# A change to a kernel

A Trainium2 kernel in raw Bass. Each change is traced through the code before it is run; then its result is given, and at the end why.

## The inputs

From the reference program:

~~~python
kernel_name = 'mk_seq_postln_d1_jaxref_r8_28b925'
_drawn_inputs = setup_inputs
def setup_inputs(seed: int=0):
    np.random.seed(seed)
    _w = jnp.asarray
    def _L0_attn_setup():
        import math
        import jax, jax.numpy as jnp
        import numpy as np
        B, T, C, H = (8, 128, 128, 16)
        HD = C // H
        key = jax.random.key(seed)
        ks = jax.random.split(key, 7)
        return {'x': jax.random.normal(ks[0], (B, T, C), dtype=jnp.float32), 'Wattn': jax.random.normal(ks[1], (C, 3 * C), dtype=jnp.float32) * 0.02, 'battn': jax.random.normal(ks[2], (3 * C,), dtype=jnp.float32) * 0.02, 'Wproj': jax.random.normal(ks[3], (C, C), dtype=jnp.float32) * 0.02, 'bproj': jax.random.normal(ks[4], (C,), dtype=jnp.float32) * 0.02, 'embk': jax.random.normal(ks[5], (T, HD), dtype=jnp.float32) * 0.02, 'embv': jax.random.normal(ks[6], (T, HD), dtype=jnp.float32) * 0.02}
    _L0_attn_in = _L0_attn_setup()
    def _L0_ffn_setup():
        import jax, jax.numpy as jnp
        import numpy as np
        B, S, H, I, E_ROUTED, TOP_K = (8, 256, 128, 256, 8, 2)
        def _expert(x, Wg, Wu, Wd):
            return jax.nn.silu(x @ Wg.T) * (x @ Wu.T) @ Wd.T
        key = jax.random.key(seed)
        ks = jax.random.split(key, 9)
        s = 0.02
        return {'x': jax.random.normal(ks[0], (B, S, H), dtype=jnp.float32), 'Wg_s': jax.random.normal(ks[1], (I, H), dtype=jnp.float32) * s, 'Wu_s': jax.random.normal(ks[2], (I, H), dtype=jnp.float32) * s, 'Wd_s': jax.random.normal(ks[3], (H, I), dtype=jnp.float32) * s, 'Wg': jax.random.normal(ks[4], (E_ROUTED, I, H), dtype=jnp.float32) * s, 'Wu': jax.random.normal(ks[5], (E_ROUTED, I, H), dtype=jnp.float32) * s, 'Wd': jax.random.normal(ks[6], (E_ROUTED, H, I), dtype=jnp.float32) * s, 'Wr': jax.random.normal(ks[7], (E_ROUTED, H), dtype=jnp.float32) * s, 'rb': jnp.zeros((E_ROUTED,), dtype=jnp.float32)}
    _L0_ffn_in = _L0_ffn_setup()
    _d = {'L0_attn_x': _L0_attn_in['x'], 'L0_attn_Wattn': _L0_attn_in['Wattn'], 'L0_attn_battn': _L0_attn_in['battn'], 'L0_attn_Wproj': _L0_attn_in['Wproj'], 'L0_attn_bproj': _L0_attn_in['bproj'], 'L0_attn_embk': _L0_attn_in['embk'], 'L0_attn_embv': _L0_attn_in['embv'], 'L0_ffn_Wg_s': _L0_ffn_in['Wg_s'], 'L0_ffn_Wu_s': _L0_ffn_in['Wu_s'], 'L0_ffn_Wd_s': _L0_ffn_in['Wd_s'], 'L0_ffn_Wg': _L0_ffn_in['Wg'], 'L0_ffn_Wu': _L0_ffn_in['Wu'], 'L0_ffn_Wd': _L0_ffn_in['Wd'], 'L0_ffn_Wr': _L0_ffn_in['Wr'], 'L0_ffn_rb': _L0_ffn_in['rb']}
    _x0 = _d['L0_attn_x']
    _d['L0_attn_x'] = jax.random.normal(jax.random.fold_in(jax.random.key(seed), 1), (16, 256, 128), dtype=_x0.dtype)
    del _x0
    return _d
def setup_inputs(seed=0):
    import zlib
    import numpy as np
    out = dict(_drawn_inputs(seed))
    spreads = {'L0_ffn_rb': (0.0, 0.8)}
    factors = {'L0_attn_Wattn': 7.242,
     'L0_attn_battn': 8.0,
     'L0_attn_Wproj': 6.179,
     'L0_attn_bproj': 2.747,
     'L0_attn_embk': 8.0,
     'L0_attn_embv': 8.0,
     'L0_ffn_Wg_s': 6.703,
     'L0_ffn_Wu_s': 6.509,
     'L0_ffn_Wd_s': 6.449,
     'L0_ffn_Wg': 8.0,
     'L0_ffn_Wu': 8.0,
     'L0_ffn_Wd': 8.0,
     'L0_ffn_Wr': 8.0}
    for name, (base, spread) in spreads.items():
        noise = np.random.default_rng([zlib.crc32(name.encode()), seed]).standard_normal(out[name].shape)
        drawn = base * np.exp(spread * noise) if base else spread * noise
        out[name] = jnp.asarray(drawn.astype(out[name].dtype))
    for name, factor in factors.items():
        out[name] = (out[name] * factor).astype(out[name].dtype)
    return out
~~~

## The kernel

This version passes the check below. Parts that the changes do not touch are left out, as marked.

~~~python
from contextlib import ExitStack
from types import SimpleNamespace
import concourse.bass as bass
from concourse import mybir
ALU = mybir.AluOpType
ACT = mybir.ActivationFunctionType
AX = mybir.AxisListType
F32 = mybir.dt.float32
F16 = mybir.dt.float16
BF16 = mybir.dt.bfloat16
P = 128
EPS = 1e-5
def attention_and_experts(nc, x, xT, Wqkv, bqk, bv, Wp, bp, ekrows, evrows, Wup, Wdn, WrT, rb,
                          ident_in, m8_in, mh_in, sel8_in, causal_in, tri_in, out):
    B, T, C = x.shape
    H = 16
    D = C // H
    REL = T - P
    G = T // 8
    PAIRS = G // 2
    SCALE = 1.0 / float(D) ** 0.5
    E1 = Wup.shape[2]
    E = E1 - 1
    I = Wup.shape[3]
    TILES = B * T // P
    assert C == P and T == 2 * P and D == 8 and I == 2 * P and REL == P
    outer = ExitStack()
    with outer:
        def sem(name):
            return outer.enter_context(nc.semaphore(name))
        def keep(name, shape, dt):
            return outer.enter_context(nc.sbuf_tensor(name, shape, dt))
        R = keep("R", [P, TILES, C], F32)
# ... lines 34 to 39 left out
        rb_bc = keep("rb_bc", [P, E], F32)
        ident = keep("ident", [P, P], F32)
        tri = keep("tri", [P, E, E], F32)
        z2 = keep("z2", [P, H, 8, 16], F32)
        yT1 = keep("yT1", [P, T], F32)
        yT2 = keep("yT2", [P, T], F32)
        den = keep("den", [P, T], F32)
        ysum = keep("ysum", [P, T], F32)
        rden = keep("rden", [P, T], F32)
        yT = keep("yT", [P, T], F32)
        xpb = keep("xpb", [P, 2, C], F32)
        rt = keep("rt", [P, 2, C], F32)
        lnst = keep("lnst", [P, 2, 6], F32)
        lnmv = keep("lnmv", [P, 2, 2], F32)
        lntmp = keep("lntmp", [P, 4, 2], F32)
        wp = keep("wp", [P, C], F32)
        y1d = [nc.dram_tensor(f"y1d{i}", [H, 2 * D, T], F32, kind="Internal").ap() for i in range(2)]
        y2d = [nc.dram_tensor(f"y2d{i}", [H, D, T], F32, kind="Internal").ap() for i in range(2)]
        y_spill = sem("y_spill")
        moe_weights_in = sem("moe_weights_in")
        w_split = sem("w_split")
        const_in = sem("const_in")
        att = ExitStack()
        with att:
            def sb(name, shape, dt):
                return att.enter_context(nc.sbuf_tensor(name, shape, dt))
# ... lines 66 to 76 left out
            ESW = T + 8
# ... lines 78 to 92 left out
            WB = [P * (g // (G // 2) + 1) for g in range(G)]
            PB = [sum(WB[:g]) for g in range(G)]
# ... lines 95 to 98 left out
            S = [att.enter_context(nc.psum_tensor(f"S{i}", [P, 512], F32)) for i in range(4)]
            TB = [att.enter_context(nc.psum_tensor(f"TB{i}", [P, 512], F32)) for i in range(3)]
            XB = att.enter_context(nc.psum_tensor("XB", [P, 512], F32))
            qd = [nc.dram_tensor(f"qd{i}", [2, D, H, T], F16, kind="Internal").ap() for i in range(2)]
# ... lines 103 to 120 left out
            score_ready = sem("score_ready")
            max_done = sem("max_done")
            exp_done = sem("exp_done")
            tr_ready = sem("tr_ready")
            tr_out_a = sem("tr_out_a")
            tr_out_v = sem("tr_out_v")
            y_ready = sem("y_ready")
            y_out_a = sem("y_out_a")
            y_out_v = sem("y_out_v")
            y_back = sem("y_back")
            ysum_done = sem("ysum_done")
            rden_done = sem("rden_done")
            qbdl_done = sem("qbdl_done")
            st_done = sem("st_done")
            ln_chain = sem("ln_chain")
            x1_done = sem("x1_done")
            xturn_ready = sem("xturn_ready")
            xh_done = sem("xh_done")
            xl_done = sem("xl_done")
            wup_in = sem("wup_in")
            yT_done = sem("yT_done")
            xpb_done = sem("xpb_done")
            proj_ready = sem("proj_ready")
            r_done = sem("r_done")
            ORDER = [15, 14, 13, 12, 11, 10, 1, 0, 9, 8, 3, 2, 7, 6, 5, 4]
            assert sorted(ORDER) == list(range(PAIRS))
            def bank(o, par):
                return S[(o + 2 * par) % 4]
            GROUPS = [(28, 1), (28, 0), (24, 1), (24, 0), (20, 1), (20, 0), (0, 0), (16, 1), (16, 0), (4, 0), (12, 0),
                      (8, 0)]
            SLOT = [3, 4, 5, 6, 7, 8, 9, 11, 12, 13, 15, None]
            NG = len(GROUPS)
            PT1_LAST = 7
            BY_ACT = [1, 3, 5, 6, 8, 10, 11]
            BY_DVE = [k for k in range(NG) if k not in BY_ACT]
            Y_ACT = [0, 2, 4]
            Y_DVE = [1, 3, 5]
            PIECES = 4
            GP = G // PIECES
            Y_SPILLS = 4 + 16
            def count(k, ks):
                return sum(1 for j in ks if j <= k)
            def y_out_wait(eng, n, k):
                if k in Y_ACT:
                    eng.wait_ge(y_out_a, n * len(Y_ACT) + count(k, Y_ACT))
                else:
                    eng.wait_ge(y_out_v, n * len(Y_DVE) + count(k, Y_DVE))
            def group_out_wait(eng, n, k):
                if k in BY_ACT:
                    eng.wait_ge(tr_out_a, n * len(BY_ACT) + count(k, BY_ACT))
                else:
                    eng.wait_ge(tr_out_v, n * len(BY_DVE) + count(k, BY_DVE))
            block = att.enter_context(nc.Block())
            @block.sync
            def _(sp):
                def load_xT(m, par):
                    sp.dma_start(xTb[par][:, :], xT[:, bass.ds(m * T, T)]).then_inc(xT_in[par], 16)
                def load_xb(n):
                    sp.dma_start(xb[:, :, :], x[bass.ds(n, 1), :, :].rearrange(
                        "o (i p) c -> p (o i) c", p=P)).then_inc(xb_in, 16)
                def spill_q(m, par):
                    sp.wait_ge(qlo_done, m + 1)
                    for a in range(2):
                        sp.dma_start(qd[par][a].rearrange("d h t -> h d t"), qs[:, a, :]).then_inc(q_spill, 16)
                def spread_q(m, par):
                    sp.wait_ge(q_spill, m * 32 + 32)
                    if not (isinstance(m, int) and m == 0):
                        sp.wait_ge(q2_done, m)
                    for a in range(2):
                        src = qd[par][a].rearrange("d h t -> d (h t)")
                        sp.dma_start(q2rep[64 * a:64 * a + 64, :, :].rearrange("p h t -> p (h t)"),
                                     src.unsqueeze(0).broadcast_to([8, D, H * T])).then_inc(q2rep_in, 16)
                def spill_y1(n, par):
                    y_out_wait(sp, n, 0)
                    y_out_wait(sp, n, 1)
                    for hq in range(4):
                        sp.dma_start(y1d[par].rearrange("(j q) r t -> q r j t", q=4)[hq],
                                     z1[32 * hq:32 * hq + 2 * D, :, :]).then_inc(y_spill, 16)
                def spill_y2(n, par, half, rs):
                    if half == 0:
                        y_out_wait(sp, n, Y_ACT[-1])
                        y_out_wait(sp, n, Y_DVE[-1])
                    for r in rs:
                        row, tt = 64 * half + D * r, 7 - r
                        at = P * half + 16 * tt
                        sp.dma_start(y2d[par].rearrange("h d t -> d h t")[:, :, at:at + 16],
                                     z2[row:row + D, :, tt, :]).then_inc(y_spill, 16)
                def back_y(n, par):
                    sp.wait_ge(y_spill, (n + 1) * (16 * Y_SPILLS))
                    sp.wait_ge(yT_done, n + 1)
                    for dst, src in ((yT1, y1d[par][:, 0:D, :]), (den, y1d[par][:, D:2 * D, :]), (yT2, y2d[par])):
                        sp.dma_start(dst[:, :], src).then_inc(y_back, 16)
                def step(n, par, first=False, last=False):
                    if not last:
                        if not first:
                            sp.wait_ge(v_ready, n)
                        load_xT(n + 1, 1 - par)
                    if not first:
                        spill_y2(n - 1, 1 - par, 0, range(8))
                    if not last:
                        spill_q(n + 1, 1 - par)
                    if not first:
                        spill_y2(n - 1, 1 - par, 1, range(4))
                    if not last:
                        spread_q(n + 1, 1 - par)
                    if not first:
                        spill_y2(n - 1, 1 - par, 1, range(4, 8))
                        back_y(n - 1, 1 - par)
                        sp.wait_ge(xpb_done, n)
                    load_xb(n)
                    spill_y1(n, par)
# ... lines 232 to 235 left out
                for dst, src in ((mh, mh_in), (m8, m8_in), (ek32, ekrows), (sel8, sel8_in), (causal, causal_in),
                                 (ident, ident_in)):
                    sp.dma_start(dst[:, :], src).then_inc(const_in, 16)
                spill_q(0, 0)
# ... lines 240 to 246 left out
            def _(pool):
# ... lines 248 to 250 left out
                pool.dma_start(evw[:, :, :, :, :].rearrange("p b j r d -> p (b j r d)"), evrows).then_inc(late_in, 16)
                pool.dma_start(wp[:, :], Wp).then_inc(late_in, 16)
                pool.dma_start(wup32, Wup[:, 0, :, :]).then_inc(wup_in, 16)
                pool.dma_start(wr32[:, :], WrT).then_inc(moe_weights_in, 16)
# ... lines 255 to 258 left out
                def mask_q_lo(m, par):
                    pool.wait_ge(qlo_done, m + 1)
                    nc.gpsimd.tensor_tensor(qbd[par][:, 1, :, :].rearrange("p g (h t) -> p g h t", h=H),
                                            qs[:, 1, :].rearrange("p (g t) -> p g t", t=8).unsqueeze(2)
                                            .broadcast_to([P, G, H, 8]),
                                            mh[:, :].rearrange("p (h t) -> p h t", h=H).unsqueeze(1)
                                            .broadcast_to([P, G, H, 8]), ALU.mult).then_inc(qbdl_done, 1)
                def residual(n):
                    pool.wait_ge(xb_in, n * 16 + 16)
                    pool.wait_ge(r_done, n + 1)
                    nc.gpsimd.tensor_tensor(xpb[:, :, :], xb[:, :, :], bp_bc[:, :].unsqueeze(1).broadcast_to([P, 2, C]),
                                            ALU.add).then_inc(xpb_done, 1)
                mask_q_lo(1, 1)
# ... lines 272 to 295 left out
            def _(pe):
                def project_qk(m, par, halfm):
                    pe.wait_ge(xT_in[par], halfm * 16 + 16)
                    if not (isinstance(m, int) and m < 2):
                        pe.wait_ge(xl_done, m - 1)
                    nc.tensor.matmul(XB[:, 0:T], wqkv[:, 0:C], xTb[par][:, :], start=True, stop=True)
                    nc.tensor.matmul(XB[:, T:2 * T], wqkv[:, C:2 * C], xTb[par][:, :], start=True,
                                     stop=True).then_inc(qk_ready, 1)
                def project_v(m, par):
                    pe.wait_ge(kf_done, m + 1)
                    nc.tensor.matmul(XB[:, 0:C], xTb[par][:, 0:P], wqkv[:, 2 * C:3 * C], start=True, stop=True)
                    nc.tensor.matmul(XB[:, C:2 * C], xTb[par][:, P:T], wqkv[:, 2 * C:3 * C], start=True,
                                     stop=True).then_inc(v_ready, 1)
                def project_out(n, m):
                    pe.wait_ge(yT_done, n + 2)
                    pe.wait_ge(v_done, m)
                    pe.wait_ge(xl_done, n + 1)
                    nc.tensor.matmul(XB[:, 0:C], yT[:, 0:P], wp[:, :], start=True, stop=True)
                    nc.tensor.matmul(XB[:, C:2 * C], yT[:, P:T], wp[:, :], start=True,
                                     stop=True).then_inc(proj_ready, 1)
                def turn_rows(n):
                    pe.wait_ge(x1_done, n + 1)
                    for i in range(2):
                        last = nc.tensor.transpose(XB[:, P * i:P * i + P], rt[:, i, :], ident[:, :])
                    last.then_inc(xturn_ready, 1)
                def scores(n, par, o, first):
# ... lines 322 to 341 left out
                    last.then_inc(score_ready, 1)
                def turn(n, k):
                    g0, blk = GROUPS[k]
                    done = 1 + max(ORDER.index(g0 // 2), ORDER.index(g0 // 2 + 1))
                    pe.wait_ge(exp_done, n * PAIRS + done)
                    if k >= 3:
                        group_out_wait(pe, n, k - 3)
                    for i in range(4):
                        at = PB[g0 + i] + P * blk
                        last = nc.tensor.transpose(TB[k % 3][:, P * i:P * i + P], prob[:, at:at + P],
                                                   ident[:, :])
                    last.then_inc(tr_ready, 1)
                def content(n, par, k, blk):
                    group_out_wait(pe, n, PT1_LAST)
                    if blk == 0:
                        group_out_wait(pe, n, BY_ACT[-1])
                        group_out_wait(pe, n, BY_DVE[-1])
                    src = (pt1 if blk else pt0)[:, :].rearrange("p (g h t) -> p g h t", h=H, t=8)
                    for jj in range(2):
                        for hq in range(4):
                            h = 4 * (2 * k + jj) + hq
                            o = bank(k, par)[32 * hq:32 * hq + 32, T * jj + P * blk:T * jj + T]
                            last = nc.tensor.matmul(o, v1[par][:, blk, h, :], src[:, :, h, :],
                                                    start=(jj == 0 and blk == 1), stop=(blk == 0),
                                                    skip_group_check=True, tile_position=(0, 32 * hq))
                    if blk == 0:
                        last.then_inc(y_ready, 1)
                def relative(n, par, loads):
                    if isinstance(n, int) and n == 0:
                        pe.wait_ge(late_in, LATE)
                    p0 = pt0[:, :].rearrange("p (b tt a h t) -> p b tt a h t", b=2, a=2, h=H, t=8)
                    p1 = pt1[:, :].rearrange("p (tt a h t) -> p tt a h t", a=2, h=H, t=8)
                    for k in loads:
                        if k >= 4:
                            y_out_wait(pe, n, k - 4)
                        for jj in range(4):
                            j = 4 * (k - 2) + jj
                            for half, blk in ((0, 0), (1, 0), (1, 1)):
                                lhs = evw[:, 1 - (half - blk), 15 - j, :, :].rearrange("p r d -> p (r d)")
                                src = p1[:, :, j // 8, :, j % 8] if blk else p0[:, half, :, j // 8, :, j % 8]
                                last = nc.tensor.matmul(bank(k, par)[64 * half:64 * half + 64, P * jj:P * jj + P], lhs, src,
                                                        start=(jj == 0 and blk == 0), stop=(half == blk),
                                                        skip_group_check=True, tile_position=(0, 64 * half))
                        last.then_inc(y_ready, 1)
                def step(n, par, halfm, first=False, last=False):
                    pe.wait_ge(qbd_done, n + 1)
                    pe.wait_ge(qbdl_done, n + 1)
                    pe.wait_ge(klo_done, n + 1)
                    pe.wait_ge(q2_done, n + 1)
                    pe.wait_ge(v_done, n + 1)
                    for o in range(PAIRS):
                        scores(n, par, o, first)
                        if o == 2 and not last:
                            project_qk(n + 1, 1 - par, halfm)
                        for k in range(NG):
                            if SLOT[k] == o:
                                turn(n, k)
                    content(n, par, 0, 1)
                    turn(n, NG - 1)
                    content(n, par, 1, 1)
                    if not last:
                        project_v(n + 1, 1 - par)
                    content(n, par, 0, 0)
                    content(n, par, 1, 0)
                    if not first:
                        project_out(n - 1, n + 1 if last else n + 2)
                    relative(n, par, range(2, 6))
                    if not first:
                        turn_rows(n - 1)
                pe.wait_ge(early_in, 48)
                project_qk(0, 0, 0)
                project_v(0, 0)
                pe.wait_ge(const_in, CONSTS)
                pe.wait_ge(ek_ready, 2)
                pe.wait_ge(zeroed, ZEROS)
                step(0, 0, 0, first=True)
                with pe.Fori(0, B // 2 - 1, 1) as i:
                    step(i * 2 + 1, 1, i + 1)
                    step(i * 2 + 2, 0, i + 1)
                step(B - 1, 1, 0, last=True)
            @block.scalar
            def _(act):
                def split_hi(m, par):
                    act.wait_ge(qk_ready, m + 1)
                    if not (isinstance(m, int) and m == 0):
                        act.wait_ge(qbd_done, m)
                        act.wait_ge(q_spill, m * 32)
                    nc.scalar.activation(qs[:, 0, :], XB[:, 0:T], ACT.Identity, bias=bqk_col[:, 0:1])
                    nc.scalar.activation(khi[par][:, :], XB[:, T:2 * T], ACT.Identity, bias=bks_col[:, 0:1],
                                         scale=SCALE).then_inc(hi_done, 1)
                def exps(n, par, o):
                    j = ORDER[o]
                    act.wait_ge(max_done, n * PAIRS + o + 1)
                    W2 = 16 * (j + 1)
                    for a in range(2):
                        g = 2 * j + a
                        last = nc.scalar.activation(prob[:, PB[g]:PB[g] + W2], bank(o, par)[:, 256 * a:256 * a + W2],
                                                    ACT.Exp, bias=nmax[:, g:g + 1])
                    last.then_inc(exp_done, 1)
                def turned(n, k):
                    g0, blk = GROUPS[k]
                    act.wait_ge(tr_ready, n * NG + k + 1)
                    dst = pt1[:, P * (g0 - G // 2):P * (g0 - G // 2) + 512] if blk else pt0[:, P * g0:P * g0 + 512]
                    nc.scalar.activation(dst, TB[k % 3][:, :], ACT.Copy).then_inc(tr_out_a, 1)
                def step(n, par, first=False, last=False):
                    for o in range(PAIRS):
                        exps(n, par, o)
                        if o == 2 and not last:
                            split_hi(n + 1, 1 - par)
                        for k in BY_ACT:
                            if SLOT[k] == o:
                                turned(n, k)
                    turned(n, NG - 1)
                    if not first:
                        act.wait_ge(y_spill, n * (16 * Y_SPILLS))
                    for k in Y_ACT:
                        act.wait_ge(y_ready, n * 6 + k + 1)
                        if k == 0:
                            nc.scalar.activation(z1[:, 0:2, :], bank(0, par)[:, :], ACT.Copy).then_inc(y_out_a, 1)
                        else:
                            j0 = 4 * (k - 2)
                            nc.scalar.activation(z2[:, :, :, j0:j0 + 4].rearrange("p h t j -> p j t h"),
                                                 bank(k, par)[:, :].rearrange("p (j t h) -> p j t h", j=4, t=8),
                                                 ACT.Copy).then_inc(y_out_a, 1)
                    if not first:
                        rows_hi(n - 1)
                def rows_hi(n):
                    act.wait_ge(xturn_ready, n + 1)
                    nc.scalar.activation(xTh[:, bass.ds(n * T, T)], XB[:, 0:T], ACT.Copy).then_inc(xh_done, 1)
                act.wait_ge(early_in, 48)
                act.wait_ge(bks_ready, 1)
                split_hi(0, 0)
                act.wait_ge(zeroed, ZEROS)
                step(0, 0, first=True)
                with act.Fori(0, B // 2 - 1, 1) as i:
                    step(i * 2 + 1, 1)
                    step(i * 2 + 2, 0)
                step(B - 1, 1, last=True)
            @block.vector
            def _(dve):
                def split_lo(m, par):
                    dve.wait_ge(hi_done, m + 1)
                    if not (isinstance(m, int) and m == 0):
                        dve.wait_ge(qbdl_done, m)
                    nc.vector.scalar_tensor_tensor(out=qs[:, 1, :], in0=XB[:, 0:T], scalar=bqk_col[:, 0:1],
                                                   in1=qs[:, 0, :], op0=ALU.add, op1=ALU.subtract).then_inc(qlo_done, 1)
                    if not (isinstance(m, int) and m == 0):
                        dve.wait_ge(klo_done, m)
                    nc.vector.tensor_scalar(kf[:, :], XB[:, T:2 * T], bqk_col[:, 1:2], SCALE, ALU.add,
                                            ALU.mult).then_inc(kf_done, 1)
                    dve.wait_ge(kf_done, m + 1)
                    nc.vector.tensor_tensor(klo[par][:, :], kf[:, :], khi[par][:, :],
                                            ALU.subtract).then_inc(klo_done, 1)
                def take_v(m, par):
                    dve.wait_ge(v_ready, m + 1)
                    nc.vector.tensor_tensor(v1[par][:, :, :, 0:D],
                                            XB[:, 0:2 * C].rearrange("p (b h d) -> p b h d", b=2, h=H),
                                            bv_bc[:, :].rearrange("p (h d) -> p h d", h=H).unsqueeze(1)
                                            .broadcast_to([P, 2, H, D]), ALU.add).then_inc(v_done, 1)
                def mask_q2(m, par, p):
                    dve.wait_ge(q2rep_in, (m + 1) * 32)
                    ins = nc.vector.tensor_tensor(q2[par][:, p * GP:p * GP + GP, :].rearrange("p g (h t) -> p g h t", h=H),
                                            q2rep[:, :, 8 * p * GP:8 * (p + 1) * GP].rearrange("p h (g t) -> p g h t", t=8),
                                            m8[:, :].rearrange("p (h t) -> p h t", h=H).unsqueeze(1)
                                            .broadcast_to([P, GP, H, 8]), ALU.mult)
                    if p == PIECES - 1:
                        ins.then_inc(q2_done, 1)
                def mask_q(m, par, p):
                    ins = nc.vector.tensor_tensor(qbd[par][:, 0, p * GP:p * GP + GP, :].rearrange("p g (h t) -> p g h t", h=H),
                                            qs[:, 0, 8 * p * GP:8 * (p + 1) * GP].rearrange("p (g t) -> p g t", t=8)
                                            .unsqueeze(2).broadcast_to([P, GP, H, 8]),
                                            mh[:, :].rearrange("p (h t) -> p h t", h=H).unsqueeze(1)
                                            .broadcast_to([P, GP, H, 8]), ALU.mult)
                    if p == PIECES - 1:
                        ins.then_inc(qbd_done, 1)
                def maxima(n, par, o):
                    j = ORDER[o]
                    W2 = 16 * (j + 1)
                    dve.wait_ge(score_ready, n * PAIRS + o + 1)
                    nc.vector.tensor_reduce(nmax[:, 2 * j:2 * j + 2],
                                            bank(o, par)[:, :].rearrange("p (a w) -> p a w", a=2)[:, :, 0:W2],
                                            AX.X, ALU.max, negate=True).then_inc(max_done, 1)
                def turned(n, k):
                    g0, blk = GROUPS[k]
                    dve.wait_ge(tr_ready, n * NG + k + 1)
                    dst = pt1[:, P * (g0 - G // 2):P * (g0 - G // 2) + 512] if blk else pt0[:, P * g0:P * g0 + 512]
                    nc.vector.tensor_copy(dst, TB[k % 3][:, :]).then_inc(tr_out_v, 1)
                def invert(n, half):
                    dve.wait_ge(y_back, n * 48 + 48)
                    nc.vector.reciprocal(rden[:, P * half:P * half + P], den[:, P * half:P * half + P]).then_inc(rden_done, 1)
                def normalise(n):
                    nc.vector.tensor_tensor(ysum[:, :], yT1[:, :], yT2[:, :], ALU.add).then_inc(ysum_done, 1)
                    dve.wait_ge(ysum_done, n + 1)
                    dve.wait_ge(rden_done, n * 2 + 2)
                    nc.vector.tensor_tensor(yT[:, :], ysum[:, :], rden[:, :], ALU.mult).then_inc(yT_done, 1)
                def residual(n):
                    dve.wait_ge(proj_ready, n + 1)
                    dve.wait_ge(xpb_done, n + 1)
                    nc.vector.tensor_tensor(rt[:, :, :], XB[:, 0:2 * C].rearrange("p (i c) -> p i c", i=2),
                                            xpb[:, :, :], ALU.add).then_inc(r_done, 1)
                def layer_norm(n):
                    dve.wait_ge(r_done, n + 2)
                    for stage in range(LN_STAGES):
                        normalise_rows(nc, dve, ln_chain, n * LN_STEPS(2), rt, 2, lnst, lnmv, lntmp, stage)
                    for i in range(2):
                        last = nc.vector.tensor_scalar(rt[:, i, :], rt[:, i, :], lnmv[:, i, 0:1], lntmp[:, 1, i:i + 1],
                                                       ALU.subtract, ALU.mult)
                    last.then_inc(x1_done, 1)
                def keep_rows(n):
                    dve.wait_ge(x1_done, n + 1)
                    dve.wait_ge(w_split, 4)
                    nc.vector.tensor_copy(R[:, bass.ds(n * 2, 2), :], rt[:, :, :]).then_inc(st_done, 1)
                def rows_lo(n):
                    dve.wait_ge(xh_done, n + 1)
                    nc.vector.tensor_tensor(xTl[:, bass.ds(n * T, T)], XB[:, 0:T], xTh[:, bass.ds(n * T, T)],
                                            ALU.subtract).then_inc(xl_done, 1)
                def take_y(n, par, k):
                    dve.wait_ge(y_ready, n * 6 + k + 1)
                    if k == 1:
                        nc.vector.tensor_copy(z1[:, 2:4, :], bank(1, par)[:, :].rearrange("p (j t) -> p j t", j=2)).then_inc(y_out_v, 1)
                    else:
                        j0 = 4 * (k - 2)
                        nc.vector.tensor_copy(z2[:, :, :, j0:j0 + 4].rearrange("p h t j -> p j t h"),
                                              bank(k, par)[:, :].rearrange("p (j t h) -> p j t h", j=4, t=8)).then_inc(y_out_v, 1)
                def step(n, par, first=False, last=False):
                    for o in range(PAIRS):
                        maxima(n, par, o)
                        if o == 3 and not last:
                            split_lo(n + 1, 1 - par)
                        if 4 <= o < 4 + PIECES and not last:
                            mask_q(n + 1, 1 - par, o - 4)
                        if 12 <= o < 12 + PIECES and not last:
                            mask_q2(n + 1, 1 - par, o - 12)
                        for k in BY_DVE:
                            if SLOT[k] == o:
                                turned(n, k)
                    if not first:
                        invert(n - 1, 0)
                    if not last:
                        take_v(n + 1, 1 - par)
                    if not first:
                        invert(n - 1, 1)
                        normalise(n - 1)
                        dve.wait_ge(y_spill, n * (16 * Y_SPILLS))
                    take_y(n, par, 1)
                    if not first:
                        residual(n - 1)
                        layer_norm(n - 1)
                    take_y(n, par, 3)
                    take_y(n, par, 5)
                    if not first:
                        keep_rows(n - 1)
                        rows_lo(n - 1)
                for par in range(2):
                    nc.vector.memset(v1[par][:, :, :, D:32], 1.0).then_inc(zeroed, 1)
                nc.vector.memset(ysum[:, :], 0.0).then_inc(r_done, 1)
                nc.vector.memset(rden[:, :], 0.0).then_inc(xl_done, 1)
                nc.vector.memset(yT[:, :], 0.0).then_inc(yT_done, 1)
                nc.vector.memset(ekl[64:P, :], 0.0).then_inc(zeroed, 1)
                dve.wait_ge(early_in, 48)
                nc.vector.tensor_scalar(bks_col[:, :], bqk_col[:, 1:2], SCALE, None, ALU.mult).then_inc(bks_ready, 1)
                split_lo(0, 0)
                take_v(0, 0)
                dve.wait_ge(const_in, CONSTS)
                for p in range(PIECES):
                    mask_q(0, 0, p)
                nc.vector.tensor_tensor(qbd[0][:, 1, :, :].rearrange("p g (h t) -> p g h t", h=H),
                                        qs[:, 1, :].rearrange("p (g t) -> p g t", t=8).unsqueeze(2)
                                        .broadcast_to([P, G, H, 8]),
                                        mh[:, :].rearrange("p (h t) -> p h t", h=H).unsqueeze(1)
                                        .broadcast_to([P, G, H, 8]), ALU.mult).then_inc(qbdl_done, 1)
                nc.vector.tensor_copy(ekh[:, :], ek32[:, :]).then_inc(ek_ready, 1)
                dve.wait_ge(ek_ready, 1)
                nc.vector.tensor_tensor(ekl[0:64, :], ek32[0:64, :], ekh[0:64, :], ALU.subtract).then_inc(ek_ready, 1)
                for p in range(PIECES):
                    mask_q2(0, 0, p)
                step(0, 0, first=True)
                with dve.Fori(0, B // 2 - 1, 1) as i:
                    step(i * 2 + 1, 1)
                    step(i * 2 + 2, 0)
                step(B - 1, 1, last=True)
        last = SimpleNamespace(y_spill=y_spill, y_spilled=16 * (Y_SPILLS * (B - 1) + 4), y1d=y1d[1], y2d=y2d[1], z2=z2,
                               yT1=yT1, yT2=yT2, den=den, ysum=ysum, rden=rden, yT=yT, wp=wp, xpb=xpb, rt=rt, lnst=lnst,
                               lnmv=lnmv, lntmp=lntmp, ident=ident, T=T)
        experts(nc, sem, last, E, E1, I, TILES, R, xTh, xTl, wuph, wupl, Wdn, wrh, wrl, rb_bc, tri, out)
CONSTS = 16 * 6
LATE = 16 * 3
ZEROS = 1 + 3
LN_STAGES = 4
def LN_STEPS(rows):
    return 2 * rows + 12
def normalise_rows(nc, dve, chain, base, src, rows, st, mv, tmp, stage):
    done = [0 if stage == 0 else 2 * rows + 3 * stage]
    def link(ins):
        done[0] += 1
        ins.then_inc(chain, 1)
    def linked(ins):
        link(ins)
        dve.wait_ge(chain, base + done[0])
    ve, r, t = tmp[:, 0, 0:rows], tmp[:, 1, 0:rows], tmp[:, 2, 0:rows]
    if stage == 0:
        for i in range(rows):
            link(nc.vector.bn_stats(st[:, i, :], src[:, i, :]))
        dve.wait_ge(chain, base + done[0])
        nc.vector.memset(tmp[:, 3, 0:1], 0.0)
        for i in range(rows):
            link(nc.vector.bn_aggr(mv[:, i, :], st[:, i, :]))
        dve.wait_ge(chain, base + done[0])
        I32 = mybir.dt.int32
        linked(nc.vector.tensor_scalar(ve, mv[:, :, 1], EPS, None, ALU.add))
        linked(nc.vector.tensor_scalar(t.bitcast(I32), ve.bitcast(I32), 1, None, ALU.logical_shift_right))
        linked(nc.vector.tensor_scalar(r.bitcast(I32), t.bitcast(I32), -1.0, float(0x5f3759df), ALU.mult, ALU.add))
        assert done[0] == 2 * rows + 3
    else:
        linked(nc.vector.scalar_tensor_tensor(out=t, in0=r, scalar=-0.5, in1=r, op0=ALU.mult, op1=ALU.mult))
        linked(nc.vector.tensor_tensor(t, t, ve, ALU.mult))
        linked(nc.vector.scalar_tensor_tensor(out=r, in0=t, scalar=1.5, in1=r, op0=ALU.add, op1=ALU.mult))
def experts(nc, sem, last, E, E1, I, TILES, R, xTh, xTl, wuph, wupl, Wdn, wrh, wrl, rb_bc, tri, out):
    C = P
    CH = 4
    NCH = TILES // CH
    TOK = CH * P
    T = last.T
    NL = TILES - T // P
    ctx = ExitStack()
    with ctx:
        def sb(name, shape, dt):
            return ctx.enter_context(nc.sbuf_tensor(name, shape, dt))
        def ps(name):
            return ctx.enter_context(nc.psum_tensor(name, [P, 512], F32))
# ... lines 672 to 674 left out
        wdnl = sb("wdnl", [P, E1, 2, C], F16)
        lnst = sb("lnst2", [P, CH, 6], F32)
        lnmv = sb("lnmv2", [P, CH, 2], F32)
        lntmp = sb("lntmp2", [P, 4, CH], F32)
        logit = sb("logit", [P, TILES, E], F32)
        pr = sb("pr", [P, TILES, E], F32)
# ... lines 681 to 689 left out
        GB = [ps(f"GB{i}") for i in range(2)]
        UB = [ps(f"UB{i}") for i in range(3)]
        DB = [ps(f"DB{i}") for i in range(2)]
        MX = ps("MX")
        LG = MX[:, T:T + TILES * E]
# ... lines 695 to 724 left out
        UNITS = 2 * E1
        SUMS = E1 * CH
        WPARTS = ((0, 2), (2, E1))
        assert E1 % 2 == 1 and UNITS % 6 == 0
        block = ctx.enter_context(nc.Block())
        @block.sync
        def _(sp):
# ... lines 732 to 734 left out
            D = last.y2d.shape[1]
            for half in range(2):
                for r in range(8):
                    row, tt = 64 * half + D * r, 7 - r
                    at = P * half + 16 * tt
                    sp.dma_start(last.y2d.rearrange("h d t -> d h t")[:, :, at:at + 16],
                                 last.z2[row:row + D, :, tt, :]).then_inc(last_spill, 16)
            sp.wait_ge(last.y_spill, last.y_spilled)
            sp.wait_ge(last_spill, 16 * 16)
            for dst, src in ((last.yT1, last.y1d[:, 0:D, :]), (last.den, last.y1d[:, D:2 * D, :]),
                             (last.yT2, last.y2d)):
                sp.dma_start(dst[:, :], src).then_inc(last_back, 16)
            with sp.Fori(0, NCH // 2, 1) as i:
# ... lines 748 to 753 left out
        def _(pe):
# ... lines 755 to 767 left out
            def down(c, e, par, first=False):
                pe.wait_ge(hi_done, c * UNITS + 2 * e + 2)
                pe.wait_ge(lo_done, c * UNITS + 2 * e + 2)
                if e >= 2 or not first:
                    pe.wait_ge(acc_done, c * SUMS + (e - 1) * CH)
                if first and e == 0:
                    pe.wait_ge(wdnl_done, 1)
                if first and e == WPARTS[1][0]:
                    pe.wait_ge(wdnl_done, 2)
                ew = e % E1
# ... lines 778 to 785 left out
            def router(t0, t1):
                for t in range(t0, t1):
                    o = LG[:, E * t:E * t + E]
                    xh, xl = xTh[:, P * t:P * t + P], xTl[:, P * t:P * t + P]
                    nc.tensor.matmul(o, xh, wrh[:, :], start=(t == t0), stop=False, skip_group_check=True)
                    nc.tensor.matmul(o, xh, wrl[:, :], start=False, stop=False, skip_group_check=True)
                    end = nc.tensor.matmul(o, xl, wrh[:, :], start=False, stop=True, skip_group_check=True)
                end.then_inc(logit_ready, 1)
            def chunk(c, par, first=False):
                for e in range(E1):
# ... lines 796 to 798 left out
                    up(c, 2 * e + 1, first)
                    if first and e == 4:
                        pe.wait_ge(last_y, 1)
                        pe.wait_ge(logit_done, 1)
                        nc.tensor.matmul(MX[:, 0:C], last.yT[:, 0:P], last.wp[:, :], start=True, stop=True)
                        nc.tensor.matmul(MX[:, C:2 * C], last.yT[:, P:T], last.wp[:, :], start=True,
                                         stop=True).then_inc(last_proj, 1)
                    if first and e == 7:
                        pe.wait_ge(last_x1, 2)
                        for i in range(2):
                            end = nc.tensor.transpose(MX[:, P * i:P * i + P], last.rt[:, i, :], last.ident[:, :])
                        end.then_inc(last_turned, 1)
                if first:
# ... lines 812 to 823 left out
        def _(act):
            def weights_hi(part):
                a, b = WPARTS[part]
                act.wait_ge(wdn_in[part], 16)
                nc.scalar.activation(wdnh[:, a:b, :, :], wdn32[:, a:b, :, :], ACT.Copy).then_inc(wdnh_done, 1)
            def silu(c, u, first):
                act.wait_ge(up_ready, c * UNITS + u + 1)
                if u >= 3 or not first:
                    act.wait_ge(hid_done, c * UNITS + u - 2)
                nc.scalar.activation(sg[u % 3][:, :], GB[u % 2][:, :], ACT.Silu).then_inc(silu_done, 1)
            def hi(c, u, first):
                act.wait_ge(hid_done, c * UNITS + u + 1)
                if u >= 6 or not first:
                    act.wait_ge(down_ready, c * E1 + (u - 6) // 2 + 1)
                nc.scalar.activation(hidh[u % 6][:, :], hid[u % 3][:, :], ACT.Copy).then_inc(hi_done, 1)
            def chunk(c, first=False, second=False):
                for u in range(UNITS):
                    silu(c, u, first)
                    if u or not first:
                        hi(c, u - 1, first)
                    if first and u == 1:
                        weights_hi(0)
                    if first and u == 3:
                        weights_hi(1)
                    if first and u == 15:
                        act.wait_ge(last_turned, 1)
                        nc.scalar.activation(xTh[:, P * NL:P * NL + T], MX[:, 0:T], ACT.Copy).then_inc(last_xh, 1)
                    if second and u == 1:
                        act.wait_ge(logit_done, 2)
                        nc.scalar.activation(pr[:, CH:, :], logit[:, CH:, :], ACT.Sigmoid).then_inc(pr_done, 1)
# ... lines 854 to 861 left out
        def _(pool):
            def lo(c, u):
                pool.wait_ge(hi_done, c * UNITS + u + 1)
                nc.gpsimd.tensor_tensor(hidl[u % 6][:, :], hid[u % 3][:, :], hidh[u % 6][:, :],
                                        ALU.subtract).then_inc(lo_done, 1)
            with pool.Fori(0, NCH, 1) as c:
                for u in range(UNITS):
                    lo(c, u)
        @block.vector
        def _(dve):
            def weights_lo(part):
                a, b = WPARTS[part]
                dve.wait_ge(wdnh_done, part + 1)
                nc.vector.tensor_tensor(wdnl[:, a:b, :, :], wdn32[:, a:b, :, :], wdnh[:, a:b, :, :],
                                        ALU.subtract).then_inc(wdnl_done, 1)
            def hidden(c, u, first):
                dve.wait_ge(silu_done, c * UNITS + u + 1)
                if u >= 3 or not first:
                    dve.wait_ge(lo_done, c * UNITS + u - 2)
                nc.vector.tensor_tensor(hid[u % 3][:, :], sg[u % 3][:, :], UB[u % 3][:, :], ALU.mult).then_inc(hid_done, 1)
            def add(c, e, par):
                dve.wait_ge(down_ready, c * E1 + e + 1)
                if e != 0:
                    dve.wait_ge(acc_done, c * SUMS + e * CH)
                ew = e % E1
                bank = DB[(e + par) % 2] if e >= 0 else DB[(e + 1 - par) % 2]
                for i in range(CH):
                    nc.vector.scalar_tensor_tensor(out=acc[par][:, i, :], in0=bank[:, P * i:P * i + P],
                                                   scalar=cwc[par][:, i, ew:ew + 1], in1=acc[par][:, i, :],
                                                   op0=ALU.mult, op1=ALU.add).then_inc(acc_done, 1)
            def begin(c, par):
                if not isinstance(c, int) or c >= 2:
                    dve.wait_ge(stored[par], (c - par) * 8)
                nc.vector.tensor_copy(acc[par][:, :, :], R[:, bass.ds(c * CH, CH), :]).then_inc(acc_in, 1)
            def rank_experts(c, par):
                mine = prc[:, :, :].unsqueeze(3).broadcast_to([P, CH, E, E])
                other = prc[:, :, :].unsqueeze(2).broadcast_to([P, CH, E, E])
                dve.wait_ge(pr_done, 1 if isinstance(c, int) and c == 0 else 2)
                nc.vector.tensor_copy(prc[:, :, :], pr[:, bass.ds(c * CH, CH), :]).then_inc(rank_chain, 1)
                dve.wait_ge(rank_chain, c * 7 + 1)
# ... lines 902 to 913 left out
            def start_sums(c):
                dve.wait_ge(acc_in, c + 1)
                dve.wait_ge(rank_chain, c * 7 + 7)
            def finish(c, par, stage):
                if stage == 0:
                    dve.wait_ge(acc_done, (c + 1) * SUMS)
                if stage < LN_STAGES:
                    normalise_rows(nc, dve, ln_chain, c * LN_STEPS(CH), acc[par], CH, lnst, lnmv, lntmp, stage)
                    return
                for i in range(CH):
                    nc.vector.tensor_scalar(acc[par][:, i, :], acc[par][:, i, :], lnmv[:, i, 0:1],
                                            lntmp[:, 1, i:i + 1], ALU.subtract, ALU.mult).then_inc(fin_done, 1)
            def last_normalise():
                dve.wait_ge(last_back, 48)
                nc.vector.tensor_tensor(last.ysum[:, :], last.yT1[:, :], last.yT2[:, :], ALU.add).then_inc(last_chain, 1)
                nc.vector.reciprocal(last.rden[:, :], last.den[:, :]).then_inc(last_chain, 1)
                dve.wait_ge(last_chain, 2)
                nc.vector.tensor_tensor(last.yT[:, :], last.ysum[:, :], last.rden[:, :], ALU.mult).then_inc(last_y, 1)
            def last_layer_norm():
                dve.wait_ge(last_proj, 1)
                nc.vector.tensor_tensor(last.rt[:, :, :], MX[:, 0:2 * C].rearrange("p (i c) -> p i c", i=2),
                                        last.xpb[:, :, :], ALU.add).then_inc(last_r, 1)
                dve.wait_ge(last_r, 1)
                for stage in range(LN_STAGES):
                    normalise_rows(nc, dve, last_ln, 0, last.rt, 2, last.lnst, last.lnmv, last.lntmp, stage)
                for i in range(2):
                    nc.vector.tensor_scalar(last.rt[:, i, :], last.rt[:, i, :], last.lnmv[:, i, 0:1],
                                            last.lntmp[:, 1, i:i + 1], ALU.subtract, ALU.mult).then_inc(last_x1, 1)
            def last_rows():
                dve.wait_ge(last_x1, 2)
                nc.vector.tensor_copy(R[:, NL:TILES, :], last.rt[:, :, :]).then_inc(last_chain, 1)
                dve.wait_ge(last_xh, 1)
                nc.vector.tensor_tensor(xTl[:, P * NL:P * NL + T], MX[:, 0:T], xTh[:, P * NL:P * NL + T],
                                        ALU.subtract).then_inc(last_xl, 1)
                dve.wait_ge(last_chain, 3)
            def add_bias(t0, t1):
                nc.vector.tensor_tensor(logit[:, t0:t1, :], LG[:, E * t0:E * t1].rearrange("p (t e) -> p t e", e=E),
                                        rb_bc[:, :].unsqueeze(1).broadcast_to([P, t1 - t0, E]), ALU.add).then_inc(logit_done, 1)
            def chunk(c, par, first=False, second=False):
                for e in range(E1):
# ... lines 954 to 966 left out
                    if e == 1:
                        rank_experts(c, par)
                        start_sums(c)
                        if first:
                            weights_lo(1)
                    if 2 <= e <= 2 + LN_STAGES and not first:
                        finish(c - 1, 1 - par, e - 2)
                    if first and e == 3:
# ... lines 975 to 993 left out
def kernel(L0_attn_x, L0_attn_Wattn, L0_attn_battn, L0_attn_Wproj, L0_attn_bproj, L0_attn_embk,
# ... lines 995 to 1002 left out
    B, T, C = x.shape
    E = L0_ffn_Wr.shape[0]
    bqkv = f(L0_attn_battn)
    last = L0_attn_embk.shape[0] - 1
    p = np.arange(128)
    dist = np.clip((p[:64, None] // 8) + T - 8 - np.arange(T + 8), 0, last)
    ekrows = np.tile(f(L0_attn_embk)[dist, p[:64, None] % 8], (2, 1))
# ... lines 1010 to 1032 left out
    args = [nc.dram_tensor(f"in_{k}", a.shape, mybir.dt.from_np(a.dtype), kind="ExternalInput").ap()
            for k, a in arrays.items()]
    out = nc.dram_tensor("out_0", x.shape, F32, kind="ExternalOutput").ap()
# ... lines 1036 to 1039 left out
~~~

## The check

Each version is built for the chip and then run in the instruction-level simulator with its race detector on. The run must end, and the outputs must be finite and agree with the reference within bounds. A version can fail by a data race, a semaphore race, a deadlock, NaN or inf, wrong values, a read of memory that it has not written, or a refusal by the build. The simulator fills memory that was never written with NaN and refuses most reads of bytes that still belong to an earlier tile. The race detector takes semaphore waits and drains, with what follows from them, as order. Queue order serves between TensorE's matmuls and transposes, except in the row-tile case below; on another engine it does not order a compute instruction's write after an earlier compute instruction's read, whatever the distance. It also counts as data races, when nothing orders them, two engines on one PSUM bank and 32-partition quadrant, reads included; two matmuls from different row tiles of one tiling mode into one bank and quadrant; and two Pool instructions in which different Q7 cores both read or both write the same 16 partitions, the cores being counted from each operand's start partition. A wait on an engine's compute instruction covers its earlier compute instructions. Most reads of SBUF or PSUM bytes last written under another tensor's name are refused, padding included.

## Change 1, to the kernel above

~~~diff
--- before.py
+++ after.py
@@ -1,5 +1,4 @@
 from contextlib import ExitStack
-from types import SimpleNamespace
 import concourse.bass as bass
 from concourse import mybir
 ALU = mybir.AluOpType
@@ -148,7 +147,7 @@
                 return S[(o + 2 * par) % 4]
             GROUPS = [(28, 1), (28, 0), (24, 1), (24, 0), (20, 1), (20, 0), (0, 0), (16, 1), (16, 0), (4, 0), (12, 0),
                       (8, 0)]
-            SLOT = [3, 4, 5, 6, 7, 8, 9, 11, 12, 13, 15, None]
+            SLOT = [3, 4, 5, 6, 7, 8, 9, 11, 12, 13, None, None]
             NG = len(GROUPS)
             PT1_LAST = 7
             BY_ACT = [1, 3, 5, 6, 8, 10, 11]
@@ -156,6 +155,8 @@
             Y_ACT = [0, 2, 4]
             Y_DVE = [1, 3, 5]
             PIECES = 4
+            HI_SLOT = [5, 7, 9, 10]
+            Q2_SLOT = [12, 13, 14, 15]
             GP = G // PIECES
             Y_SPILLS = 4 + 16
             def count(k, ks):
@@ -397,8 +398,9 @@
                             if SLOT[k] == o:
                                 turn(n, k)
                     content(n, par, 0, 1)
+                    turn(n, NG - 2)
+                    content(n, par, 1, 1)
                     turn(n, NG - 1)
-                    content(n, par, 1, 1)
                     if not last:
                         project_v(n + 1, 1 - par)
                     content(n, par, 0, 0)
@@ -451,6 +453,7 @@
                         for k in BY_ACT:
                             if SLOT[k] == o:
                                 turned(n, k)
+                    turned(n, NG - 2)
                     turned(n, NG - 1)
                     if not first:
                         act.wait_ge(y_spill, n * (16 * Y_SPILLS))
@@ -568,10 +571,12 @@
                         maxima(n, par, o)
                         if o == 3 and not last:
                             split_lo(n + 1, 1 - par)
-                        if 4 <= o < 4 + PIECES and not last:
-                            mask_q(n + 1, 1 - par, o - 4)
-                        if 12 <= o < 12 + PIECES and not last:
-                            mask_q2(n + 1, 1 - par, o - 12)
+                        for p in range(PIECES):
+                            if HI_SLOT[p] == o and not last:
+                                mask_q(n + 1, 1 - par, p)
+                        for p in range(PIECES):
+                            if Q2_SLOT[p] == o and not last:
+                                mask_q2(n + 1, 1 - par, p)
                         for k in BY_DVE:
                             if SLOT[k] == o:
                                 turned(n, k)
@@ -620,14 +625,18 @@
                     step(i * 2 + 1, 1)
                     step(i * 2 + 2, 0)
                 step(B - 1, 1, last=True)
-        last = SimpleNamespace(y_spill=y_spill, y_spilled=16 * (Y_SPILLS * (B - 1) + 4), y1d=y1d[1], y2d=y2d[1], z2=z2,
-                               yT1=yT1, yT2=yT2, den=den, ysum=ysum, rden=rden, yT=yT, wp=wp, xpb=xpb, rt=rt, lnst=lnst,
-                               lnmv=lnmv, lntmp=lntmp, ident=ident, T=T)
+        last = LastSequence(T, y1d[1], y2d[1], y_spill, 16 * (Y_SPILLS * (B - 1) + 4))
+        last.z2, last.yT1, last.yT2, last.den, last.ysum, last.rden, last.yT = z2, yT1, yT2, den, ysum, rden, yT
+        last.wp, last.xpb, last.rt, last.ident = wp, xpb, rt, ident
+        last.lnst, last.lnmv, last.lntmp = lnst, lnmv, lntmp
         experts(nc, sem, last, E, E1, I, TILES, R, xTh, xTl, wuph, wupl, Wdn, wrh, wrl, rb_bc, tri, out)
 CONSTS = 16 * 6
 LATE = 16 * 3
 ZEROS = 1 + 3
 LN_STAGES = 4
+class LastSequence:
+    def __init__(self, T, y1d, y2d, y_spill, y_spilled):
+        self.T, self.y1d, self.y2d, self.y_spill, self.y_spilled = T, y1d, y2d, y_spill, y_spilled
 def LN_STEPS(rows):
     return 2 * rows + 12
 def normalise_rows(nc, dve, chain, base, src, rows, st, mv, tmp, stage):
~~~

### Trace

1. The hunks in order.
 - The `SimpleNamespace` import goes.
 - `SLOT[10]` changes from 15 to `None`, for group 10 = `(12, 0)`.
 - New lists `HI_SLOT = [5, 7, 9, 10]` and `Q2_SLOT = [12, 13, 14, 15]`.
 - PE tail: `content(n, par, 0, 1)`, then `turn(n, NG - 2)`, `content(n, par, 1, 1)`, `turn(n, NG - 1)`. Touches S banks, TB[1], TB[2], `exp_done`, `tr_ready`.
 - ACT tail: `turned(n, NG - 2)` before `turned(n, NG - 1)`. Touches pt0 and `tr_out_a`.
 - DVE: the `mask_q` pieces move from o = 4, 5, 6, 7 to 5, 7, 9, 10; `mask_q2` stays at 12 to 15.
 - `last` becomes a `LastSequence` object with attributes set afterwards.

2. Object. `experts` and its printed helpers use y_spill, y_spilled, y1d, y2d, z2, yT1, yT2, den, ysum, rden, yT, wp, xpb, rt, lnst, lnmv, lntmp, ident and T. The constructor sets T, y1d, y2d, y_spill and y_spilled in the argument order of the call, and the three assignment lines set the other fourteen. The class sits at module level and is looked up only when the kernel is called. No buffer changes its name, so this hunk moves no instruction.

3. Mask pieces. With four pieces, GP = 8, and p = 0..3 still covers groups 0..31 once. `qbd_done` rises at p = 3, now at o = 10. Does anything need it earlier? PE waits for it only at the next step's start, and ACT's `split_hi` for the following sequence waits `qbd_done >= m` before overwriting qs. The reads of `qs[:, 0, :]` follow DVE's `hi_done` wait in `split_lo` at o = 3. The old qbd[1-par] was read by the previous step's scores. DVE at o = 5 has waited on this step's `score_ready`, which covers earlier PE instructions. Later is no weaker; closed.

4. TB rotation. turn(10) writes TB[1], last used by k = 7, and waits `group_out_wait(pe, n, 7)`: `tr_out_v >= 5n + 4`. turn(11) writes TB[2], last used by k = 8, and waits `tr_out_a >= 7n + 5`. BY_ACT holds both 10 and 11, so ACT copies 10 at `tr_ready >= 12n + 11` and 11 at `12n + 12`, in PE's order. Counts per step remain 12, 7 and 5. DVE's k = 9 waits 12n + 10, raised at o = 13. No count shifts.

5. Could the new tail deadlock? PE reaches turn(10) after content(0, 1), which needs DVE's k = 7 at o = 11. That needs turn(7) on PE at o = 11, already issued. ACT reaches `turned(n, 10)` after exps(15), which need scores 15, issued before the PE tail. turn(10) needs 14 exps of the step, turn(11) needs 16; ACT performs all 16 before its tail. content with blk = 0 waits for k = 11 and k = 9, both produced without waiting for content. No cycle.

6. pt0 rows. turned(10) writes pt0 columns 1536..2047, last read by the previous step's content and relative matmuls. The `tr_ready` of this step comes later on PE and covers them. Readers of group 10 wait `group_out_wait(pe, n, BY_ACT[-1])`, all seven ACT copies. Closed.

7. The wait removed with turn(10) from o = 15. Its line is `pe.wait_ge(exp_done, n * PAIRS + done)`. For g0 = 12, ORDER.index(6) = 13 and ORDER.index(7) = 12, so done = 14: exps(12) and exps(13) had finished before PE left the loop. What now stands before content(0, 1)? The turn that is last in the loop is k = 9 at o = 13, g0 = 4: ORDER.index(2) = 11 and ORDER.index(3) = 10, so done = 12. Only o = 0..11 are covered.

8. Which bank does content(0, 1) write? `bank(k, par)` with k = 0, par = 0 is S[0]; with par = 1 it is S[2]. Scores at o = 12 use `bank(12, par)` = S[12 % 4] = S[0], or S[14 % 4] = S[2]. content(0, 1) writes all four 32-partition quadrants, columns 128 to 255 and 384 to 511, with start=True at jj = 0. `exps(n, par, 12)` reads `bank(12, par)` on ACT, 128 columns for each of two halves (j = 7, W2 = 128), and `maxima(n, par, 12)` reads it on DVE.

9. Is there another closing wait? content(0, 1) has `group_out_wait(pe, n, PT1_LAST)` with k = 7: `tr_out_v >= 5n + 4`, raised by DVE at o = 11, before `maxima(12)`. It covers neither the maxima nor the exps of o = 12. turn(9) also waits for k = 6, ACT's copy at o = 9. turn(8) at o = 12 waits for k = 5. ACT's copy of k = 8 follows exps(12) and would cover it, but PE waits for k = 8 only in turn(11), after both blk = 1 contents.

10. The middle lines of `scores` are left out. Reuse of a four-bank ring needs o - 4 released: for o = 15 that is exps(11), `exp_done >= 16n + 12`; releasing o = 12 would belong to a score 16 that does not exist. Nothing printed gives `exp_done >= 16n + 13` before content(0, 1).

11. The same test for the other output banks. content(1, 1) writes bank 1, held by o = 13, and now follows turn(10) with its 14: closed. relative k = 2 and 3 write the banks of o = 14 and 15 after turn(11), done = 16: closed. Only bank 0 lost its release. In step n = 0, PE may pass with exp_done at 12 and write S[0] while ACT's exps(12) is pending; n = 1 has 28 against a needed 29 on S[2]; n = 15 has 252 against 253.

12. Consequence by rule. The Trainium skill's PSUM page says that TensorE writing and ScalarE or VectorE reading one bank and quadrant at once collide, and that such accesses must be guarded by semaphore. Here the write can also overwrite scores not yet read. An unlucky schedule could give wrong values as well, but the missing order exists in every step, from n = 0.

13. Weighing: the namespace, slot moves, semaphore counts and TB reuse hold. The fault is content(0, 1) against the o = 12 readers of its bank, unless a left-out line in `scores` waits beyond its own ring need. The forecast is a data race in PSUM.

Verdict before the run: it fails with a data race (chance of passing: 8 in 100).

### Result

The version failed with a data race.

~~~text
PsumBankConflict: PSUM bank conflict (core 0): PE WRITE(S0) and the earlier DVE READ(S0) both use PSUM bank 0, partitions 0-31, and nothing orders them: the earlier instruction is DVE instruction #46 and engine PE is only synchronized with DVE instructions through #45.
Prior Instruction I-2562 : DVE TensorReduce wait:S[score_ready]>=13 out=[dt.float32@nmax_set+14:[[32, 128], [1, 2]]] in=[dt.float32@S0_set:[[512, 128], [256, 2], [1, 128]]] op=AluOpType.max axis=AxisListType.X negate=True  update:S[max_done]++1
Current Instruction I-615 :  PE Matmult wait:S[tr_out_v]>=4 out=[dt.float32@S0_set+128:[[512, 32], [1, 128]]] in=[dt.float32@pt1_set:[[2048, 128], [128, 16], [1, 8]], dt.float32@v1_0_set+512:[[1024, 128], [1, 32]]] start_tensor_calc=True stop_tensor_calc=False tile_size=(128, 32) tile_position=(0, 0) 
~~~

## Trying a fix

Step 8 found this fault: I-615 is `content(0, 0, 0, 1)`, whose `tr_out_v` wait of 4 covers DVE through #45; I-2562, #46, is `maxima` at o = 12, waiting for `score_ready` 13. The repair needs `exp_done` 13 before that content, covering both readers.

~~~diff
--- before.py
+++ after.py
@@ -398,4 +398,5 @@
                             if SLOT[k] == o:
                                 turn(n, k)
+                    pe.wait_ge(exp_done, n * PAIRS + 13)
                     content(n, par, 0, 1)
                     turn(n, NG - 2)
~~~

`exp_done` at 16n + 13 follows `exps` of o = 12, which itself waits for that slot's `max_done`, so both readers precede the write to S[0] or S[2]. The wait needs only scores already issued, so no cycle arises, and no count changes. `turn(n, NG - 2)` and `turn(n, NG - 1)` release the other three banks with 14 and 16. A second fault hidden behind the first remains possible in left-out lines, but every printed reuse holds. Chance of passing: 93 in 100.

The patched version passed the check.

The run confirms that `exp_done` 13 orders S[0]'s readers before the write, and no second fault appeared; the patched version was not run on a chip. At n = 1 and n = 15 the same line asks for 29 and 253. It cures the fault and keeps all of the change. It gives up only the overlap of `content(n, par, 0, 1)` with the o = 12 readers. The other hunks passed together.

## Why change 1 failed

The deciding rule is in the Trainium skill's PSUM page: two engines may not access one bank and quadrant at once, even at different columns.

In the kernel before the change, `turn(n, 10)` stood at o = 15, before `content(n, par, 0, 1)`. Its wait of 14 covered `exps` of o = 12, and through `max_done` also `maxima` of o = 12.

The bytes are disjoint: the matmul writes columns 128 to 255 and, for jj = 1, 384 to 511, while the readers take 0 to 127 and 256 to 383. By the PSUM page an overlap in time on a chip still raises `PSUM_COLLISION`, and readers mostly get wrong data.

The trace in hindsight. The forecast was right. Steps 7 to 9 decided it, and they hold.

Step 12 is false in "the write can also overwrite scores not yet read": the written and the read columns are disjoint. Wrong values could come from the collision, not from overwriting.

Step 10 rested on the left-out lines of `scores`. The result settles that nothing there orders the DVE read before the write. That the ACT read of o = 12 was unordered too is likely, but the message does not name it. The patched version orders both.

To carry over. When a transpose or other waiting step is moved past a matmul that reuses a PSUM bank, recompute which semaphore value its removed wait gave and check that every earlier access by another engine to the same bank and quadrant, even at other columns, is still covered.
